# A change to a kernel

A Trainium2 kernel in raw Bass. Each change is traced through the code before it is run; then its result is given, and at the end why.

## The inputs

From the reference program:

~~~python
kernel_name = 'mk_gnn_preln_d2_gnn_r8_153af7'
~~~

The reference program's inputs, by name, type and shape:

~~~text
x: float32 [6250, 64]
src: int32 [200000]
dst: int32 [200000]
edge_type_8: int32 [200000]
L0_gnn_W1_1: float32 [64, 64]
L0_gnn_W2_1: float32 [64, 64]
L0_gnn_W1_2: float32 [64, 64]
L0_gnn_W2_2: float32 [64, 64]
L1_gnn_weight_r: float32 [8, 64, 64]
~~~

## The kernel

This version passes the check below. Parts that the changes do not touch are left out, as marked.

~~~python
from contextlib import ExitStack
import concourse.bass as bass
from concourse import mybir
P = 128
F32 = mybir.dt.float32
BF16 = mybir.dt.bfloat16
F16 = mybir.dt.float16
I32 = mybir.dt.int32
U32 = mybir.dt.uint32
ALU = mybir.AluOpType
ACT = mybir.ActivationFunctionType
X = mybir.AxisListType.X
EPS = 1e-5
BANK = 512
GROUP = 8
ROW = 32
GROUP_TILES = 3
PIECES = 3
WIN = 128
MARGIN = 62
PAIR_ROW = 16
UNIT = 16
UNITS = 3
UNIT_PAIRS = UNIT // 2
# ... lines 25 to 30 left out
    z.D = D
    z.R = R
    z.NB = -(-N // P)
# ... lines 34 to 45 left out
    z.KEYS = GROUP * z.NB
    z.STEP = 4
    z.SEG = -(-N // BANK)
    z.ITERS = (z.NP + P // 2) // (P + UNITS * UNIT)
    z.DENSE = z.ITERS * P - P // 2
    z.PAIR_BLOCK = z.DENSE // P
    z.PAIR_BLOCKS = z.NB - z.PAIR_BLOCK
    z.PB = P // 2
    z.PKEYS = 2 * R * z.NB
# ... lines 55 to 143 left out
def prepare(nc, z, m, d, sem):
# ... lines 145 to 156 left out
    pair_hot, pair_counted, pair_copied, pair_total, total_copied, pair_prefix = (sem(f"pairs_{n}") for n in (
# ... lines 158 to 161 left out
    with ExitStack() as ctx:
        sb = lambda n, s, t: ctx.enter_context(nc.sbuf_tensor(n, s, t))
# ... lines 164 to 167 left out
        low, key = sb("low_f", edge, F32), sb("key_f", edge, F32)
        dst, src, idx = sb("dst_f", edge, F32), sb("src_f", edge, F32), sb("row_f", edge, F32)
        centre = sb("centre", edge, F32)
        pair_key = low_i[:, :].bitcast(F32)
# ... lines 172 to 198 left out
        with nc.Block() as block:
            @block.sync
            def _(sp):
# ... lines 202 to 215 left out
                for f in range(2):
                    rows = bass.AP(d.scr.tensor, f * z.SCR, [[ROW, z.TROWS], [1, P]])
# ... lines 218 to 222 left out
                for i, f in enumerate((0, 2)):
                    rows = bass.AP(d.scr.tensor, f * z.SCR + z.PBASE * PAIR_ROW, [[PAIR_ROW, z.PROWS], [1, P]])
# ... lines 225 to 260 left out
            def _(t):
                t.wait_ge(counted, 1)
                for h in range(heads):
                    mm = t.matmul(p_cnt[0:z.NB, 0:z.GB], hot_hi[:, h, :], hot_mid[:, h, :],
# ... lines 265 to 273 left out
                for h in range(z.PHEADS):
                    mm = t.matmul(p_cnt[0:z.PB, 128:128 + z.NB], hot_pair[h // H2][:, h % H2, :], hot_block[:, h, :],
# ... lines 276 to 285 left out
                for n, (f, t0, cntt) in enumerate(flat_groups):
# ... lines 287 to 289 left out
                    for j in range(cntt):
                        mm = t.transpose(turn[n % 4][:, j * z.Q:(j + 1) * z.Q], what[:, (t0 + j) * P:(t0 + j + 1) * P],
                                         m.ident[0:z.Q, 0:z.Q])
                    mm.then_inc(flat_made, 1)
                for k in range(z.CT // 4):
# ... lines 295 to 299 left out
                    for f in range(2):
                        for j in range(4):
                            at = (f * 4 + j) * z.NB
                            mm = t.transpose(turn[(len(flat_groups) + k) % 4][:, at:at + z.NB],
# ... lines 304 to 306 left out
            def _(v):
# ... lines 308 to 422 left out
                for n, (f, t0, cntt) in enumerate(flat_groups):
                    v.wait_ge(flat_made, n + 1)
                    from_ = turn[n % 4][:, 0:cntt * z.Q].rearrange("p (j q) -> p q j", j=cntt)
                    at = lambda b: b[:, :].rearrange("p (q t) -> p q t", t=z.QT)[:, :, t0:t0 + cntt]
# ... lines 427 to 447 left out
def build(nc, z, m, d, sem):
    low_hot, key_hot, group_made, pair_copied = (sem(n) for n in (
# ... lines 450 to 454 left out
    with ExitStack() as ctx:
        sb = lambda n, s, t: ctx.enter_context(nc.sbuf_tensor(n, s, t))
        low = sb("low_hot_buf", [P, 2, P, 12], BF16)
        keys = sb("key_hot_buf", [P, 2, 12, z.KEYS], BF16)
        a_buf = sb("a_buf", [P, pairs, 2, z.KEYS], BF16)
        bank = [ctx.enter_context(nc.psum_tensor(f"pair{i}", [P, 2, BANK], F32)) for i in range(2)]
        degree = ctx.enter_context(nc.psum_tensor("degree", [P, BANK], F32))
        general = general_buffers(nc, z, ctx, "deg")
        gsem = general_run(m, sem, 0)
        with nc.Block() as block:
# ... lines 465 to 486 left out
            def _(t):
# ... lines 488 to 490 left out
                with t.Else():
# ... lines 492 to 494 left out
                    def degrees_of(q):
                        for c in range(2):
                            mm = t.matmul(degree[:, 0:z.KEYS], m.ident16[:, :], a_buf[:, q, c, :],
                                          start=False, stop=False)
                        return mm
                    with t.Fori(0, z.NB) as b:
                        for q in range(pairs):
                            t.wait_ge(pair_copied, pairs * b + (q + 1))
                            for c in range(2):
# ... lines 504 to 507 left out
                                for j in range(GROUP_TILES):
                                    at = g * GROUP_TILES + j
                                    mm = t.matmul(bank[q % 2][:, c, 0:z.KEYS], low[:, at // 12 % 2, :, at % 12],
# ... lines 511 to 538 left out
            def _(sp):
# ... lines 540 to 542 left out
                with sp.Else():
                    sp.sem_inc(stored[0], 16)
                    sp.sem_inc(stored[1], 16)
                    flat = a_buf[:, :, :, :].rearrange("p q c k -> p (q c k)")
# ... lines 547 to 556 left out
    it.hot = sem("general_hot")
    it.index = sem("general_index")
    it.used = sem("general_used")
# ... lines 560 to 569 left out
    it.rows = [sem(f"general_rows{run}{j}") for j in range(8 if run > 0 else 0)]
    g = m.general
    it.hot, it.index, it.used, it.summed, it.moved = g.hot, g.index, g.used, g.summed, g.moved
    it.staged, it.turned, it.placed, it.own = g.staged, g.turned, g.placed, g.own
    return it
def general_buffers(nc, z, ctx, tag):
    sb = lambda n, s, t: ctx.enter_context(nc.sbuf_tensor(f"{n}_{tag}", s, t))
    it = Named()
    it.rows = sb("general_rows", [P, 8, z.D + 1], F32)
    it.hot = sb("general_hot", [P, 8, BANK], F32)
    it.index = sb("general_index", [P, 8], U32)
    it.place = sb("general_place", [P, z.TILES], F32)
    it.sums = sb("general_sums", [z.D + 1, z.SEG * BANK], F32)
    it.stage = sb("general_stage", [z.D + 1, P], F32)
    it.acc = ctx.enter_context(nc.psum_tensor(f"general_acc_{tag}", [P, BANK], F32))
    it.turn = ctx.enter_context(nc.psum_tensor(f"general_turn_{tag}", [P, BANK], F32))
# ... lines 586 to 588 left out
def general_vector(v, z, m, w, s, kind):
    groups = z.TILES // 8
    p0, b0 = s.run * z.SEG, s.run * z.NB
# ... lines 592 to 599 left out
    before = s.own.n
# ... lines 601 to 614 left out
    with v.Fori(0, z.NB) as b:
        v.wait_ge(s.turned, b + (b0 + 1))
        if kind == "degree":
            v.tensor_copy(m.deg_out[:, bass.ds(b, 1)], w.turn[:, 0:1]).then_inc(s.placed, 1)
        else:
            if kind == "sum":
                v.tensor_copy(m.deg_in[:, bass.ds(b, 1)], w.turn[:, z.D:z.D + 1])
            v.tensor_copy(m.s[:, bass.ds(b, 1), :].rearrange("p b f -> p (b f)"), w.turn[:, 0:z.D]).then_inc(s.placed, 1)
    v.wait_ge(s.placed, b0 + z.NB + 1)
def general_tensor(t, z, m, w, s, kind):
    groups = z.TILES // 8
    p0, b0 = s.run * z.SEG, s.run * z.NB
    R = general_width(z, kind)
    if s.run == 0:
        t.sem_inc(s.used, 1)
        t.sem_inc(s.placed, 1)
    with t.Fori(0, z.SEG) as p:
        t.wait_ge(s.moved, p + (p0 + s.run + 1))
        t.nop(nofuse=True)
        t.matmul(w.acc[0:R, :], m.zeros[0:1, 0:R], m.zeros[0:1, :], start=True, stop=False)
        with t.Fori(0, groups) as i:
            t.wait_ge(s.hot, p * groups + i + (p0 * groups + 1))
            t.nop(nofuse=True)
            if kind != "degree":
                for j in range(8):
                    t.wait_ge(s.rows[j], (p * groups + i) * 16 + 16)
                    t.nop(nofuse=True)
            for j in range(8):
                rows = m.ones[:, 0:1] if kind == "degree" else w.rows[:, j, 0:R]
                mm = t.matmul(w.acc[0:R, :], rows, w.hot[:, j, :], start=False, stop=False)
            mm.then_inc(s.used, 1)
        t.matmul(w.acc[0:R, :], m.zeros[0:1, 0:R], m.zeros[0:1, :], start=False, stop=True).then_inc(s.summed, 1)
    with t.Fori(0, z.NB) as b:
        t.wait_ge(s.placed, b + (b0 + 1))
        t.wait_ge(s.staged, b + (b0 + 1))
        t.nop(nofuse=True)
        t.transpose(w.turn[:, 0:R], w.stage[0:R, :], m.ident[0:R, 0:R]).then_inc(s.turned, 1)
def general_scalar(a, z, m, w, s, kind):
    groups = z.TILES // 8
    p0, b0 = s.run * z.SEG, s.run * z.NB
    R = general_width(z, kind)
    if kind != "degree":
        index = m.src_index if kind == "sum" else m.row_index
        with a.Fori(0, z.SEG) as p:
            with a.Fori(0, groups) as i:
                a.wait_ge(s.used, p * groups + i + (p0 * groups + 1))
                a.copy(w.index[:, :], index[:, bass.ds(8 * i, 8)]).then_inc(s.index, 1)
    a.wait_ge(s.moved, (s.run + 1) * (z.SEG + 1))
    with a.Fori(0, z.NB) as b:
        a.wait_ge(s.placed, b + (b0 + 1))
        a.copy(w.stage[0:R, :], w.sums[0:R, bass.ds(P * b, P)]).then_inc(s.staged, 1)
def general_gpsimd(g, z, m, d, w, s, kind):
    if kind == "degree":
        g.nop(nofuse=True)
# ... lines 669 to 672 left out
    with g.Fori(0, z.SEG) as p:
        with g.Fori(0, groups) as i:
            g.wait_ge(s.index, p * groups + i + (i0 + 1))
            g.nop(nofuse=True)
            for j in range(8):
                g.indirect_dma_start(w.rows[:, j, 0:z.D], None, table,
                                     bass.IndirectOffsetOnAxis(ap=w.index[:, j:j + 1], axis=0)).then_inc(s.rows[j], 16)
def parts(nc, z, m, d, sem, layer):
# ... lines 681 to 709 left out
def aggregate(nc, z, m, d, sem, layer):
# ... lines 711 to 713 left out
    with ExitStack() as ctx:
        a_in = ctx.enter_context(nc.sbuf_tensor(f"a_in{layer}", [P, 3, z.GB * z.KEYS], BF16))
        bank = [ctx.enter_context(nc.psum_tensor(f"sums{layer}{i}", [P, BANK], F32)) for i in range(3)]
        general = general_buffers(nc, z, ctx, f"sum{layer}")
# ... lines 718 to 725 left out
        with nc.Block() as block:
# ... lines 727 to 739 left out
            def _(t):
                bad = t.value_load(m.flag[0:1, 0:1], min_val=0, max_val=1024)
                with t.If(bad > 0):
                    general_tensor(t, z, m, general, gsem, "sum")
                with t.Else():
                    t.sem_inc(blocks_made, 3)
                    t.sem_inc(sums_out, 3)
                    def products(b, i, u):
                        t.wait_ge(loaded[u], 16 * i + 16)
                        t.wait_ge(sums_out, b + 1)
                        for k in range(z.NB):
                            mm = t.matmul(bank[u][:, 0:cols], a_in[:, u, k::z.NB], m.parts[:, k, :],
                                          start=(k == 0), stop=(k == z.NB - 1))
                        mm.then_inc(blocks_made, 1)
                    over_blocks(t, products)
            @block.vector
            def _(v):
                bad = v.value_load(m.flag[0:1, 0:1], min_val=0, max_val=1024)
                with v.If(bad > 0):
                    general_vector(v, z, m, general, gsem, "sum")
                with v.Else():
                    def sums(b, i, u):
# ... lines 762 to 775 left out
            def _(a):
                bad = a.value_load(m.flag[0:1, 0:1], min_val=0, max_val=1024)
                with a.If(bad > 0):
                    general_scalar(a, z, m, general, gsem, "sum")
# ... lines 780 to 783 left out
            def _(g):
                bad = g.value_load(m.flag[0:1, 0:1], min_val=0, max_val=1024)
                with g.If(bad > 0):
                    general_gpsimd(g, z, m, d, general, gsem, "sum")
CHUNK = 7
HALVES = ((0, 4), (4, 3))
def convolve(nc, z, m, d, sem, layer):
    uv_ready, turned, uvt_ready, made, used, step = (sem(f"{n}{layer}") for n in (
        "uv_ready", "uv_turned", "uvt_ready", "conv_made", "conv_used", "conv_step"))
    assert z.NB % CHUNK == 0 and 2 * z.D == P
    with ExitStack() as ctx:
        sb = lambda n, s: ctx.enter_context(nc.sbuf_tensor(n, s, F32))
        uv = [sb(f"uv{layer}{i}", [P, n, 2, z.D]) for i, (_, n) in enumerate(HALVES)]
        ds_ = [sb(f"di_s{layer}{i}", [P, n, z.D]) for i, (_, n) in enumerate(HALVES)]
        uvt = [sb(f"uvt{layer}{i}", [P, n * P]) for i, (_, n) in enumerate(HALVES)]
        tb = [ctx.enter_context(nc.psum_tensor(f"uv_turn{layer}{i}", [P, BANK], F32)) for i in range(2)]
        ob = [ctx.enter_context(nc.psum_tensor(f"conv_out{layer}{i}", [P, BANK], F32)) for i in range(2)]
        with nc.Block() as block:
            @block.vector
            def _(v):
                steps = 8
                with v.Fori(0, z.NB // CHUNK) as i:
# ... lines 806 to 811 left out
                    for h, (b0, n) in enumerate(HALVES):
                        at = bass.ds(CHUNK * i + b0, n)
                        v.wait_ge(turned, 2 * i + (h + 1))
                        did(v.tensor_tensor(ds_[h][:, :, :], m.s[:, at, :], bcast(m.di[:, at], 2, [P, n, z.D]), ALU.mult))
                        did(v.tensor_tensor(uv[h][:, :, 0, :], ds_[h][:, :, :], m.h[:, at, :], ALU.add))
                        did(v.tensor_tensor(uv[h][:, :, 1, :], ds_[h][:, :, :], m.h[:, at, :], ALU.mult))
                        v.sem_inc(uv_ready, 1)
                    for h, (b0, n) in enumerate(HALVES):
                        at = bass.ds(CHUNK * i + b0, n)
                        v.wait_ge(made, 2 * i + (h + 1))
                        out = ob[h][:, 0:n * z.D].rearrange("p (b f) -> p b f", b=n)
                        if layer == 0:
                            did(v.tensor_scalar(m.h[:, at, :], out, 0.0, None, ALU.max))
                        else:
                            did(v.tensor_tensor(m.x[:, at, :], out, m.x[:, at, :], ALU.add))
                        v.sem_inc(used, 1)
            @block.tensor
            def _(t):
                t.sem_inc(turned, 2)
                t.sem_inc(used, 2)
                t.sem_inc(uvt_ready, 2)
                with t.Fori(0, z.NB // CHUNK) as i:
                    for h, (b0, n) in enumerate(HALVES):
                        t.wait_ge(uv_ready, 2 * i + (h + 1))
                        t.wait_ge(uvt_ready, 2 * i + (h + 1))
                        for j in range(n):
                            mm = t.transpose(tb[h][:, j * P:(j + 1) * P], uv[h][:, j, :, :].rearrange("p k f -> p (k f)"),
                                             m.ident[:, :])
                        mm.then_inc(turned, 1)
                    for h, (b0, n) in enumerate(HALVES):
                        t.wait_ge(uvt_ready, 2 * i + (h + 3))
                        t.wait_ge(used, 2 * i + (h + 1))
                        for j in range(n):
                            mm = t.matmul(ob[h][:, j * z.D:(j + 1) * z.D], uvt[h][:, j * P:(j + 1) * P],
                                          m.w12[:, layer, :], start=True, stop=True)
                        mm.then_inc(made, 1)
            @block.scalar
            def _(a):
                with a.Fori(0, z.NB // CHUNK) as i:
                    for h, (b0, n) in enumerate(HALVES):
                        a.wait_ge(turned, 2 * i + (h + 3))
                        a.copy(uvt[h][:, :], tb[h][:, 0:n * P]).then_inc(uvt_ready, 1)
def norm_again(nc, z, m, d, sem):
    landed, turned, patterns = sem("pair_rows_landed"), sem("pairs_turned"), sem("pair_patterns")
    per = BANK // z.PB
    banks = -(-z.PAIR_BLOCKS // per)
    with ExitStack() as ctx:
        sb = lambda n, s: ctx.enter_context(nc.sbuf_tensor(n, s, F32))
        got = sb("pair_got", [z.PB, z.PAIR_BLOCKS, 2, P])
        offset = sb("pair_offset", [P, z.PAIR_BLOCKS * z.PB])
        rest = sb("rest2", [P, z.NB, z.D])
        turn = [[ctx.enter_context(nc.psum_tensor(f"pair_turn{f}{i}", [P, BANK], F32)) for i in range(banks)]
                for f in range(2)]
        with nc.Block() as block:
            @block.gpsimd
            def _(g):
                g.wait_ge(m.pair_rows_out, 32)
                for b in range(z.PAIR_BLOCKS):
                    g.indirect_dma_start(got[:, b, :, :].rearrange("p f e -> p (f e)"), None,
                                         d.pair_rows.rearrange("r f e -> r (f e)"),
                                         bass.IndirectOffsetOnAxis(ap=m.pair_row[:, b:b + 1], axis=0)).then_inc(landed, 16)
                g.iota(offset[:, :], pattern=[[z.PKEYS, z.PAIR_BLOCKS * z.PB]], base=z.PKEYS * z.PB * z.PAIR_BLOCK,
                       channel_multiplier=0, allow_small_or_imprecise_dtypes=True).then_inc(patterns, 1)
            @block.tensor
            def _(t):
                t.wait_ge(landed, 16 * z.PAIR_BLOCKS)
                for f in range(2):
                    for b in range(z.PAIR_BLOCKS):
                        mm = t.transpose(turn[f][b // per][:, b % per * z.PB:(b % per + 1) * z.PB], got[:, b, f, :],
                                         m.ident[0:z.PB, 0:z.PB])
                mm.then_inc(turned, 1)
            @block.vector
            def _(v):
# ... lines 885 to 889 left out
                n = z.PAIR_BLOCKS * z.PB
                c.did(v.memset(m.pair_low[:, n:], 0.0))
                c.did(v.memset(m.pair_key[:, n:], -1.0))
                for i in range(banks):
                    a, w = i * BANK, min(BANK, n - i * BANK)
                    c.did(v.tensor_copy(m.pair_low[:, a:a + w], turn[0][i][:, 0:w]))
                    c.did(v.tensor_tensor(m.pair_key[:, a:a + w], turn[1][i][:, 0:w], offset[:, a:a + w], ALU.subtract))
# ... lines 897 to 901 left out
def relation_table(nc, z, m, d, sem):
# ... lines 903 to 906 left out
    with ExitStack() as ctx:
        sb = lambda n, s: ctx.enter_context(nc.sbuf_tensor(n, s, F32))
        hs = [sb(f"hs{i}", [P, n, z.D]) for i, (_, n) in enumerate(HALVES)]
        ht = [sb(f"ht{i}", [z.D, n * P]) for i, (_, n) in enumerate(HALVES)]
        tab = [sb(f"tab{i}", [P, n, RF]) for i, (_, n) in enumerate(HALVES)]
        tb = [ctx.enter_context(nc.psum_tensor(f"h_turn{i}", [P, BANK], F32)) for i in range(2)]
        bank = [ctx.enter_context(nc.psum_tensor(f"table{i}", [P, BANK], F32)) for i in range(4)]
        with nc.Block() as block:
            @block.tensor
            def _(t):
                for s, n in ((turned, 2), (ht_ready, 2), (by_scalar, 2), (by_vector, 1)):
                    t.sem_inc(s, n)
                with t.Fori(0, z.NB // CHUNK) as i:
                    for h, (b0, n) in enumerate(HALVES):
                        t.wait_ge(staged, 2 * i + (h + 1))
                        t.wait_ge(ht_ready, 2 * i + (h + 1))
                        t.nop(nofuse=True)
                        for j in range(n):
                            mm = t.transpose(tb[h][0:z.D, j * P:(j + 1) * P], hs[h][:, j, :], m.ident[:, :])
                        mm.then_inc(turned, 1)
                    for h, (b0, n) in enumerate(HALVES):
                        t.wait_ge(ht_ready, 2 * i + (h + 3))
                        for j in range(n):
                            at = b0 + j
                            if at % 2 == 0:
                                t.wait_ge(by_scalar, 4 * i + (at // 2 + 1))
                            else:
                                t.wait_ge(by_vector, 3 * i + (at // 2 + 1))
                            t.matmul(bank[at % 4][:, 0:RF], ht[h][:, j * P:(j + 1) * P],
# ... lines 936 to 938 left out
            def _(a):
                with a.Fori(0, z.NB // CHUNK) as i:
                    for h, (b0, n) in enumerate(HALVES):
                        a.wait_ge(turned, 2 * i + (h + 1))
                        a.copy(hs[h][:, :, :], m.h[:, bass.ds(CHUNK * i + b0, n), :]).then_inc(staged, 1)
                    for h, (b0, n) in enumerate(HALVES):
                        a.wait_ge(stored[h], 16 * i + 16)
                        for j in range(n):
                            if (b0 + j) % 2 == 0:
                                a.wait_ge(block_made, CHUNK * i + (b0 + j + 1))
                                a.copy(tab[h][:, j, :], bank[(b0 + j) % 4][:, 0:RF]).then_inc(by_scalar, 1)
            @block.vector
            def _(v):
                with v.Fori(0, z.NB // CHUNK) as i:
                    for h, (b0, n) in enumerate(HALVES):
                        v.wait_ge(turned, 2 * i + (h + 3))
                        v.tensor_copy(ht[h][:, :], tb[h][0:z.D, 0:n * P]).then_inc(ht_ready, 1)
                    for h, (b0, n) in enumerate(HALVES):
                        v.wait_ge(stored[h], 16 * i + 16)
                        for j in range(n):
                            if (b0 + j) % 2 == 1:
                                v.wait_ge(block_made, CHUNK * i + (b0 + j + 1))
                                v.tensor_copy(tab[h][:, j, :], bank[(b0 + j) % 4][:, 0:RF]).then_inc(by_vector, 1)
            @block.sync
            def _(sp):
# ... lines 964 to 966 left out
                with sp.Fori(0, z.NB // CHUNK) as i:
                    for h, (b0, n) in enumerate(HALVES):
                        sp.wait_ge(by_scalar, 4 * i + (2 + 2 * (h + 1)))
                        sp.nop(nofuse=True)
                        sp.wait_ge(by_vector, 3 * i + (1 + 2 + h))
                        sp.nop(nofuse=True)
                        sp.dma_start(table[:, bass.ds(CHUNK * i + b0, n), :], tab[h][:, :, :]).then_inc(stored[h], 16)
                for h in range(2):
                    sp.wait_ge(stored[h], 16 * (z.NB // CHUNK + 1))
GATHERS = 8
SLOTS = 4
BATCH = 4
def relate(nc, z, m, d, sem):
    index_ready, hot_ready, used, added = (sem(f"relate_{n}") for n in ("index", "hot", "used", "added"))
    rows_in = [sem(f"relation_rows_in{k}") for k in range(SLOTS)]
    staged, turned, placed = (sem(f"relate_{n}") for n in ("staged", "turned", "placed"))
    batch_made, pair_made, pair_copied, unit_used, unit_reduced = (sem(f"dense_{n}") for n in (
        "hot_made", "pair_made", "pair_copied", "unit_used", "unit_reduced"))
    units_turned, turned_copied, weighted, dense_placed = (sem(f"dense_{n}") for n in (
        "turned", "turned_copied", "weighted", "placed"))
    span = z.STEP * (GATHERS - 1) + WIN
    PAIRS = UNITS * UNIT_PAIRS
    BATCHES = PAIRS // BATCH
# ... lines 990 to 1012 stand in the diff
        tb = bank
        gsem = general_run(m, sem, 3)
        with nc.Block() as block:
            @block.scalar
            def _(a):
                bad = a.value_load(m.flag[0:1, 0:1], min_val=0, max_val=1024)
                with a.If(bad > 0):
                    general_scalar(a, z, m, general, gsem, "relation")
                with a.Else():
# ... lines 1022 to 1055 stand in the diff
                    a.wait_ge(dense_placed, z.ITERS + 2)
                    a.copy(sums[:, DCOL - P // 2:DCOL], sums[:, z.DENSE - P // 2 + MARGIN:z.DENSE + MARGIN])\
                     .then_inc(dense_placed, 1)
                    a.wait_ge(dense_placed, z.ITERS + 3)
                    for first, last, at in ((0, z.PAIR_BLOCK, MARGIN), (z.PAIR_BLOCK, z.NB, DCOL - z.DENSE)):
# ... lines 1061 to 1067 stand in the diff
                bad = g.value_load(m.flag[0:1, 0:1], min_val=0, max_val=1024)
                with g.If(bad > 0):
                    general_gpsimd(g, z, m, d, general, gsem, "relation")
                with g.Else():
                    table = d.t_table.rearrange("n r f -> (n r) f")
                    with g.Fori(0, z.ITERS) as i:
                        for k in range(SLOTS):
                            g.wait_ge(index_ready, SLOTS * i + (k + 1))
                            g.nop(nofuse=True)
                            for j in range(GATHERS):
                                g.indirect_dma_start(rows[:, k, j, :], None, table,
                                                     bass.IndirectOffsetOnAxis(ap=index[:, k, j:j + 1], axis=0)
                                                     ).then_inc(rows_in[k], 16)
            @block.vector
            def _(v):
                bad = v.value_load(m.flag[0:1, 0:1], min_val=0, max_val=1024)
                with v.If(bad > 0):
                    general_vector(v, z, m, general, gsem, "relation")
                with v.Else():
                    def pair_hots(i, n):
                        at = PAIRS * i + (z.PB // 2 + BATCH * n)
                        v.tensor_tensor(low[:, n % 2, :, :], m.iota_low[:, :, 0:BATCH],
                                        bcast(m.pair_low[:, bass.ds(at, BATCH)], 1, [P, P, BATCH]), ALU.is_equal)
                        for j in range(BATCH):
                            ins = v.tensor_scalar(keys[:, n % 2, j, :], m.iota_keys[:, :],
                                                  m.pair_key[:, bass.ds(at + j, 1)], None, ALU.is_equal)
                        ins.then_inc(batch_made, 1)
                    def batch(i, n):
                        v.wait_ge(pair_made, PAIRS * i + BATCH * (n - 1))
                        pair_hots(i, n)
                    def window_hots(i, k):
                        v.wait_ge(used, SLOTS * i + (k + 1))
                        v.tensor_tensor(hot[:, k % 2, :, :], bcast(m.iota_row[:, 0:WIN], 1, [P, GATHERS, WIN]),
                                        bcast(m.in_window[:, bass.ds(GATHERS * (SLOTS * i + k), GATHERS)], 2,
                                              [P, GATHERS, WIN]), ALU.is_equal).then_inc(hot_ready, 1)
                    def add_window(i, k):
                        v.wait_ge(used, SLOTS * i + (k + 3))
                        v.wait_ge(added, SLOTS * i + (k + 2))
# ... lines 1106 to 1138 stand in the diff
                            v.tensor_copy(m.s[:, bass.ds(CHUNK * i + b0, n), :],
                                          tb[h][:, 0:n * z.D].rearrange("p (b f) -> p b f", b=n)).then_inc(placed, 1)
            @block.tensor
            def _(t):
                bad = t.value_load(m.flag[0:1, 0:1], min_val=0, max_val=1024)
# ... lines 1144 to 1168 stand in the diff
                        t.matmul(bank[k % 2][0:z.D, 0:span], m.zeros[0:1, 0:z.D], m.zeros[0:1, 0:span],
                                 start=True, stop=False)
                        t.wait_ge(hot_ready, SLOTS * i + (k + 1))
                        t.wait_ge(rows_in[k], 16 * GATHERS * i + 16 * GATHERS)
                        t.nop(nofuse=True)
                        for j in range(GATHERS):
                            mm = t.matmul(bank[k % 2][0:z.D, z.STEP * j:z.STEP * j + WIN], rows[:, k, j, :],
                                          hot[:, k % 2, j, :], start=False, stop=(j == GATHERS - 1))
                        mm.then_inc(used, 1)
# ... lines 1178 to 1189 stand in the diff
                                          turned_sums[:, r::z.R], start=(r == 0), stop=(r == z.R - 1))
# ... lines 1191 to 1211 stand in the diff
                    t.sem_inc(turned, 2)
                    t.sem_inc(placed, 2)
                    with t.Fori(0, z.NB // CHUNK) as i:
                        for h, (b0, n) in enumerate(HALVES):
                            t.wait_ge(staged, 2 * i + (h + 1))
                            t.wait_ge(placed, 2 * i + (h + 1))
                            t.nop(nofuse=True)
                            for j in range(n):
                                mm = t.transpose(tb[h][:, j * z.D:(j + 1) * z.D], stage[h][:, j * P:(j + 1) * P],
                                                 m.ident[0:z.D, 0:z.D])
                            mm.then_inc(turned, 1)
def finish(nc, z, m, d, sem):
    ready, out_sem = sem("out_ready"), sem("out_stored")
    full = [P, z.NB, z.D]
    rem = z.N - (z.NB - 1) * P
    with nc.Block() as block:
        @block.vector
# ... lines 1229 to 1255 left out
def program(nc, x, src, dst, etype, w1_1, w2_1, w1_2, w2_2, w3, out, stop=None):
# ... lines 1257 to 1270 left out
    d.rows = dram("edge_rows", (z.TROWS, 2, P), F32)
    d.pair_rows = dram("pair_rows", (z.PROWS, 2, P), F32)
    d.a = dram("adjacency", (z.NB, P, z.GB * z.KEYS), BF16)
    d.g_table = dram("g_rows", (z.NP, z.D), F32)
    d.t_table = dram("relation_rows", (z.NP, z.R, z.D), F32)
    with ExitStack() as ctx:
        sb = lambda n, s, t: ctx.enter_context(nc.sbuf_tensor(n, s, t))
# ... lines 1278 to 1281 left out
        m.general = general_semaphores(sem)
# ... lines 1283 to 1287 left out
        m.low = sb("low", [P, z.NB * z.CT], BF16)
# ... lines 1289 to 1294 left out
        m.deg_in = sb("deg_in", [P, z.NB], F32)
        m.do = sb("do", [P, z.NB], F32)
        m.di = sb("di", [P, z.NB], F32)
        m.stat = sb("stat", [P, 4, z.NB], F32)
        m.w12 = sb("w12", [P, 2, z.D], F32)
        m.w3 = sb("w3", [z.D, z.R, z.D], F32)
        m.iota_row = sb("iota_row", [P, BANK], F32)
        m.iota_part = sb("iota_part", [P, 1], F32)
        m.iota_keys = sb("iota_keys", [P, z.PKEYS], F16)
        m.pair_row = sb("pair_row", [z.PB, z.PAIR_BLOCKS], U32)
        m.iota_low = sb("iota_low", [P, P, 12], BF16)
        m.ident = sb("ident", [P, P], F32)
        m.ident16 = sb("ident16", [P, P], BF16)
        m.before = sb("before", [P, P], F32)
        m.zeros = sb("zeros", [P, BANK], F32)
        m.ones = sb("ones", [P, 1], F32)
        m.ones16 = sb("ones16", [P, 1, 2], BF16)
# ... lines 1312 to 1319 stand in the diff
            later,
            lambda: build(nc, z, m, d, sem),
            lambda: parts(nc, z, m, d, sem, 0),
            lambda: aggregate(nc, z, m, d, sem, 0),
            lambda: convolve(nc, z, m, d, sem, 0),
            lambda: parts(nc, z, m, d, sem, 1),
            lambda: aggregate(nc, z, m, d, sem, 1),
            lambda: convolve(nc, z, m, d, sem, 1),
            lambda: norm_again(nc, z, m, d, sem),
            lambda: relation_table(nc, z, m, d, sem),
            lambda: relate(nc, z, m, d, sem),
            lambda: finish(nc, z, m, d, sem),
        ]
        for stage in stages[:stop]:
            stage()
        return m
_INS = ["x", "src", "dst", "edge_type_8", "L0_gnn_W1_1", "L0_gnn_W2_1", "L0_gnn_W1_2", "L0_gnn_W2_2",
# ... lines 1337 to 1350 left out
~~~

## The check

Each version is built for the chip and then run in the instruction-level simulator with its race detector on. The run must end, and the outputs must be finite and agree with the reference within bounds. A version can fail by a data race, a semaphore race, a deadlock, NaN or inf, wrong values, a read of memory that it has not written, or a refusal by the build. The simulator fills memory that was never written with NaN and refuses most reads of bytes that still belong to an earlier tile. The race detector takes semaphore waits and drains, with what follows from them, as order. Queue order serves between TensorE's matmuls and transposes, except in the row-tile case below; on another engine it does not order a compute instruction's write after an earlier compute instruction's read, whatever the distance. It also counts as data races, when nothing orders them, two engines on one PSUM bank and 32-partition quadrant, reads included; two matmuls from different row tiles of one tiling mode into one bank and quadrant; and two Pool instructions in which different Q7 cores both read or both write the same 16 partitions, the cores being counted from each operand's start partition. A wait on an engine's compute instruction covers its earlier compute instructions. Most reads of SBUF or PSUM bytes last written under another tensor's name are refused, padding included.

## Change 1, to the kernel above

~~~diff
--- before.py
+++ after.py
@@ -990,23 +990,26 @@
     NEW = UNITS * UNIT
     DCOL = z.STEP * SLOTS * GATHERS * z.ITERS + 2 * P
     parts_cols = PIECES * z.D
-    assert SLOTS * GATHERS * z.STEP == P and span + z.DENSE + P // 2 <= DCOL - P // 2 - NEW + NEW
+    assert SLOTS * GATHERS * z.STEP == P and z.DENSE + P // 2 + span <= DCOL
     assert DCOL + NEW * z.ITERS <= z.SEG * BANK and z.PAIR_BLOCK % CHUNK == 0
     with ExitStack() as ctx:
         sb = lambda n, s, t: ctx.enter_context(nc.sbuf_tensor(n, s, t))
         general = general_buffers(nc, z, ctx, "relation")
         index = sb("relate_index", [P, SLOTS, GATHERS], U32)
-        rows = sb("relate_rows", [P, SLOTS, GATHERS, z.D], F32)
-        hot = general.hot[:, 0:2 * GATHERS * WIN // BANK, :].rearrange("p a b -> p (a b)")\
-                     .rearrange("p (k j w) -> p k j w", k=2, j=GATHERS)
+        flat = general.hot[:, :, :].rearrange("p a b -> p (a b)")
+        hots, gathered = 2 * GATHERS * WIN, SLOTS * GATHERS * z.D
+        hot = flat[:, 0:hots].rearrange("p (k j w) -> p k j w", k=2, j=GATHERS)
+        rows = flat[:, hots:hots + gathered].rearrange("p (k j f) -> p k j f", k=SLOTS, j=GATHERS)
         sums = general.sums[0:z.D, :]
         low = sb("pair_low_hot", [P, 2, P, BATCH], BF16)
         keys = sb("pair_key_hot", [P, 2, BATCH, z.PKEYS], BF16)
         a_buf = [m.s[:, :, :].rearrange("p b f -> p (b f)").bitcast(BF16),
-                 sb("unit_a", [P, UNIT_PAIRS * z.PKEYS], BF16)[:, :]]
-        per_relation = sb("unit_sums", [P, UNITS, z.D], F32)
-        turned_sums = sb("unit_sums_turned", [z.D, UNITS * P], F32)
-        stage = [sb(f"relate_stage{i}", [z.D, n * P], F32) for i, (_, n) in enumerate(HALVES)]
+                 *(sb(f"unit_a{i}", [P, UNIT_PAIRS * z.PKEYS], BF16)[:, :] for i in (1, 2))]
+        halves, turned_cols = CHUNK * P, UNITS * P
+        stage = [general.place[0:z.D, b0 * P:(b0 + n) * P] for b0, n in HALVES]
+        turned_sums = general.place[0:z.D, halves:halves + turned_cols]
+        per_relation = general.place[:, halves + turned_cols:halves + turned_cols + UNITS * z.D]\
+                              .rearrange("p (u f) -> p u f", u=UNITS)
         bank = [ctx.enter_context(nc.psum_tensor(f"window{i}", [P, BANK], F32)) for i in range(2)]
         pair_bank = [ctx.enter_context(nc.psum_tensor(f"pair_bank{i}", [P, 2, BANK], F32)) for i in range(2)]
         unit_bank, tail_bank = general.turn, general.acc
@@ -1022,34 +1025,42 @@
                     def next_index(i, k):
                         a.copy(index[:, k, :], m.row_index[:, bass.ds(GATHERS * (SLOTS * i + k), GATHERS)])\
                          .then_inc(index_ready, 1)
-                    def copy_unit(i, u):
-                        if u != 1:
-                            a.wait_ge(unit_used, UNITS * i + (1 if u == 0 else 2))
-                        for p in range(u * UNIT_PAIRS, (u + 1) * UNIT_PAIRS):
+                    def copy_pairs(i, first, last):
+                        for p in range(first, last):
                             a.wait_ge(pair_made, PAIRS * i + (p + 1))
                             at = p % UNIT_PAIRS * z.PKEYS
-                            a.copy(a_buf[u % 2][:, at:at + z.PKEYS].rearrange("p (c k) -> p c k", c=2),
+                            a.copy(a_buf[p // UNIT_PAIRS % UNITS][:, at:at + z.PKEYS].rearrange("p (c k) -> p c k", c=2),
                                    pair_bank[p % 2][:, :, 0:z.KEYS]).then_inc(pair_copied, 1)
+                    def buffer_free(i, u):
+                        a.wait_ge(unit_used, UNITS * i + u)
                     def copy_turned(i):
                         a.wait_ge(units_turned, i + 1)
-                        a.copy(turned_sums[:, :], tail_bank[0:z.D, 0:UNITS * P]).then_inc(turned_copied, 1)
+                        a.copy(turned_sums, tail_bank[0:z.D, 0:UNITS * P]).then_inc(turned_copied, 1)
                     def place(i):
                         a.wait_ge(weighted, i + 1)
                         a.copy(sums[:, bass.ds(NEW * i + (DCOL - NEW), NEW)],
                                tail_bank[0:z.D, UNITS * P:UNITS * P + NEW]).then_inc(dense_placed, 1)
                     for k in range(SLOTS):
                         next_index(0, k)
+                    copy_pairs(0, 0, UNIT_PAIRS)
                     with a.Fori(0, z.ITERS) as i:
-                        copy_unit(i, 0)
+                        buffer_free(i, 1)
+                        copy_pairs(i, UNIT_PAIRS, 2 * UNIT_PAIRS)
                         copy_turned(i)
-                        for k in range(SLOTS):
-                            a.wait_ge(used, SLOTS * i + (k + 3))
-                            next_index(i + 1, k)
-                            if k == 0:
-                                copy_unit(i, 1)
-                                place(i)
-                            if k == 1:
-                                copy_unit(i, 2)
+                        a.wait_ge(used, SLOTS * i + 3)
+                        next_index(i + 1, 0)
+                        buffer_free(i, 2)
+                        copy_pairs(i, 2 * UNIT_PAIRS, 2 * UNIT_PAIRS + BATCH)
+                        a.wait_ge(used, SLOTS * i + 4)
+                        next_index(i + 1, 1)
+                        copy_pairs(i, 2 * UNIT_PAIRS + BATCH, 3 * UNIT_PAIRS)
+                        place(i)
+                        a.wait_ge(used, SLOTS * i + 5)
+                        next_index(i + 1, 2)
+                        buffer_free(i, 3)
+                        copy_pairs(i, 3 * UNIT_PAIRS, 4 * UNIT_PAIRS)
+                        a.wait_ge(used, SLOTS * i + 6)
+                        next_index(i + 1, 3)
                     copy_turned(z.ITERS)
                     place(z.ITERS)
                     a.wait_ge(added, SLOTS * z.ITERS + 2)
@@ -1061,7 +1072,7 @@
                         with a.Fori(first // CHUNK, last // CHUNK) as i:
                             for h, (b0, n) in enumerate(HALVES):
                                 a.wait_ge(turned, 2 * i + (h + 1))
-                                a.copy(stage[h][:, :], sums[:, bass.ds(P * (CHUNK * i + b0) + at, n * P)])\
+                                a.copy(stage[h], sums[:, bass.ds(P * (CHUNK * i + b0) + at, n * P)])\
                                  .then_inc(staged, 1)
             @block.gpsimd
             def _(g):
@@ -1106,33 +1117,34 @@
                         at = sums[:, bass.ds(z.STEP * GATHERS * (SLOTS * i + k), span)]
                         v.tensor_tensor(at, bank[k % 2][0:z.D, 0:span], at, ALU.add).then_inc(added, 1)
                     def reduce_unit(i, u):
-                        v.wait_ge(unit_used, UNITS * i + (u + 2))
-                        at = u % 2 * parts_cols
+                        v.wait_ge(unit_used, UNITS * i + (u + 3))
                         v.tensor_reduce(per_relation[:, u, :],
-                                        unit_bank[:, at:at + parts_cols].rearrange("p (k f) -> p f k", k=PIECES),
+                                        unit_bank[:, 0:parts_cols].rearrange("p (k f) -> p f k", k=PIECES),
                                         X, ALU.add).then_inc(unit_reduced, 1)
                     v.memset(sums[:, 0:DCOL - P // 2], 0.0).then_inc(added, 2)
                     v.memset(per_relation[:, :, :], 0.0).then_inc(unit_reduced, 1)
                     pair_hots(0, 0)
                     pair_hots(0, 1)
+                    batch(0, 2)
+                    batch(0, 3)
                     with v.Fori(0, z.ITERS) as i:
                         window_hots(i, 0)
-                        batch(i, 2)
-                        add_window(i, 0)
-                        batch(i, 3)
                         window_hots(i, 1)
                         batch(i, 4)
                         batch(i, 5)
                         reduce_unit(i, 0)
-                        add_window(i, 1)
+                        add_window(i, 0)
                         window_hots(i, 2)
                         batch(i, 6)
-                        add_window(i, 2)
+                        add_window(i, 1)
+                        window_hots(i, 3)
                         batch(i, 7)
                         reduce_unit(i, 1)
-                        window_hots(i, 3)
+                        add_window(i, 2)
+                        batch(i, 8)
+                        batch(i, 9)
+                        reduce_unit(i, 2)
                         add_window(i, 3)
-                        reduce_unit(i, 2)
                     with v.Fori(0, z.NB // CHUNK) as i:
                         for h, (b0, n) in enumerate(HALVES):
                             v.wait_ge(turned, 2 * i + (h + 3))
@@ -1144,25 +1156,28 @@
                 with t.If(bad > 0):
                     general_tensor(t, z, m, general, gsem, "relation")
                 with t.Else():
-                    def build_unit(i, u):
-                        for p in range(u * UNIT_PAIRS, (u + 1) * UNIT_PAIRS):
-                            if p % BATCH == 0:
-                                t.wait_ge(batch_made, BATCHES * i + (p // BATCH + 1))
-                            t.wait_ge(pair_copied, PAIRS * i + (p + 1))
-                            for c in range(2):
-                                mm = t.matmul(pair_bank[p % 2][:, c, 0:z.KEYS], low[:, p // BATCH % 2, :, p % BATCH],
-                                              keys[:, p // BATCH % 2, p % BATCH, c * z.KEYS:(c + 1) * z.KEYS],
-                                              start=True, stop=True)
-                            mm.then_inc(pair_made, 1)
-                    def use_unit(i, u):
-                        t.wait_ge(pair_copied, PAIRS * i + ((u + 1) * UNIT_PAIRS + 2))
-                        if u != 1:
-                            t.wait_ge(unit_reduced, UNITS * i + (1 if u == 0 else 2))
-                        at = u % 2 * parts_cols
-                        for k in range(z.NB):
-                            mm = t.matmul(unit_bank[:, at:at + parts_cols], a_buf[u % 2][:, k::z.NB],
-                                          m.parts[:, k, 0:parts_cols], start=(k == 0), stop=(k == z.NB - 1))
-                        mm.then_inc(unit_used, 1)
+                    def build_pair(i, p):
+                        if p % BATCH == 0:
+                            t.wait_ge(batch_made, BATCHES * i + (p // BATCH + 1))
+                        t.wait_ge(pair_copied, PAIRS * i + (p + 1))
+                        for c in range(2):
+                            mm = t.matmul(pair_bank[p % 2][:, c, 0:z.KEYS], low[:, p // BATCH % 2, :, p % BATCH],
+                                          keys[:, p // BATCH % 2, p % BATCH, c * z.KEYS:(c + 1) * z.KEYS],
+                                          start=True, stop=True)
+                        mm.then_inc(pair_made, 1)
+                    def build_under_use(i, u, first, last):
+                        if first == 0:
+                            t.wait_ge(unit_reduced, UNITS * i + (u + 1))
+                        each = -(-z.NB // UNIT_PAIRS)
+                        for q in range(first, last):
+                            build_pair(i, (u + 1) * UNIT_PAIRS + q)
+                            if q == 0:
+                                t.wait_ge(pair_copied, PAIRS * i + ((u + 1) * UNIT_PAIRS + 2))
+                            for k in range(q * each, min((q + 1) * each, z.NB)):
+                                mm = t.matmul(unit_bank[:, 0:parts_cols], a_buf[u][:, k::z.NB],
+                                              m.parts[:, k, 0:parts_cols], start=(k == 0), stop=(k == z.NB - 1))
+                        if last == UNIT_PAIRS:
+                            mm.then_inc(unit_used, 1)
                     def sum_group(i, k):
                         t.wait_ge(added, SLOTS * i + (k + 1))
                         t.nop(nofuse=True)
@@ -1178,12 +1193,13 @@
                     def turn_units(i):
                         t.wait_ge(unit_reduced, UNITS * i + 1)
                         t.nop(nofuse=True)
+                        t.wait_ge(dense_placed, i + 1)
+                        t.nop(nofuse=True)
                         for u in range(UNITS):
                             mm = t.transpose(tail_bank[0:z.D, u * P:(u + 1) * P], per_relation[:, u, :], m.ident[:, :])
                         mm.then_inc(units_turned, 1)
                     def weigh(i):
                         t.wait_ge(turned_copied, i + 1)
-                        t.wait_ge(dense_placed, i + 1)
                         t.nop(nofuse=True)
                         for r in range(z.R):
                             mm = t.matmul(tail_bank[0:z.D, UNITS * P:UNITS * P + NEW], m.w3[:, r, :],
@@ -1191,21 +1207,21 @@
                         mm.then_inc(weighted, 1)
                     t.sem_inc(used, 2)
                     t.sem_inc(pair_copied, 2)
-                    t.sem_inc(unit_used, 1)
+                    t.sem_inc(unit_used, 2)
                     t.sem_inc(dense_placed, 1)
+                    for p in range(UNIT_PAIRS):
+                        build_pair(0, p)
                     with t.Fori(0, z.ITERS) as i:
-                        build_unit(i, 0)
+                        build_under_use(i, 0, 0, UNIT_PAIRS)
                         turn_units(i)
                         sum_group(i, 0)
-                        build_unit(i, 1)
+                        build_under_use(i, 1, 0, BATCH)
+                        sum_group(i, 1)
+                        build_under_use(i, 1, BATCH, UNIT_PAIRS)
                         weigh(i)
-                        sum_group(i, 1)
-                        use_unit(i, 0)
-                        build_unit(i, 2)
                         sum_group(i, 2)
-                        use_unit(i, 1)
+                        build_under_use(i, 2, 0, UNIT_PAIRS)
                         sum_group(i, 3)
-                        use_unit(i, 2)
                     turn_units(z.ITERS)
                     weigh(z.ITERS)
                     t.wait_ge(added, SLOTS * z.ITERS + 2)
@@ -1312,8 +1328,8 @@
         m.flag = sb("flag", [1, 1], I32)
         def later():
             m.parts = sb("parts", [P, z.NB, PIECES * z.D + 1], BF16)
-            m.pair_low = sb("pair_low", [P, z.PAIR_BLOCKS * z.PB + UNIT_PAIRS], BF16)
-            m.pair_key = sb("pair_keys", [P, z.PAIR_BLOCKS * z.PB + UNIT_PAIRS], F32)
+            m.pair_low = sb("pair_low", [P, z.PAIR_BLOCKS * z.PB + 2 * UNIT_PAIRS], BF16)
+            m.pair_key = sb("pair_keys", [P, z.PAIR_BLOCKS * z.PB + 2 * UNIT_PAIRS], F32)
         stages = [
             lambda: constants(nc, z, m, sem),
             lambda: prepare(nc, z, m, d, sem),
~~~

### Trace

1. The diff in order.
   - Asserts: the `span` bound is rewritten.
   - Buffers: `rows` and `hot` become views of `general.hot`. `a_buf` grows to three entries. `stage`, `turned_sums` and `per_relation` become views of `general.place`.
   - Scalar: `copy_unit` becomes `copy_pairs` plus `buffer_free` on `unit_used`, with a prologue copy and a new loop order.
   - Vector: `reduce_unit` waits `u + 3` and always reads columns 0:192 of `unit_bank`. Batches 2 and 3 move before the loop, and batches 4 to 9 sit inside.
   - Tensor: `build_under_use` replaces `build_unit` and `use_unit`. The `dense_placed` wait moves into `turn_units`, and the `unit_used` seed becomes 2.
   - `m.pair_low` and `m.pair_key` gain 8 columns.

2. Sizes. `turned_sums[:, r::z.R]` must give NEW = 48 columns from 384, so R = 8. 2·D = P gives D = 64. The asserts on CHUNK and the columns fit NB = 49, ITERS = 36, PAIR_BLOCK = 35, PAIR_BLOCKS = 14: NP = 6272 and 176·36 − 64 = 6272. These numbers are used below. KEYS = 392 and PKEYS = 784.

3. Do the views fit? `flat` has 8·512 = 4096 columns. `hots` is 2·8·128 = 2048 and `gathered` is 4·8·64 = 2048, which fills it exactly without overlap. In `general.place` the stage takes 896, `turned_sums` 384 and `per_relation` 192, 1472 in all, against z.TILES. The line that sets TILES is left out, so this stays open. `a_buf[0]` needs 8·784 = 6272 bf16, and `m.s` holds 49·64·2 = 6272.

4. Space. One extra `unit_a` is 12544 bytes. The removed tensors are 8192 + 768 + 1536 + 3584 = 14080 bytes. The stage shrinks; the longer-lived pair arrays grow by 48 bytes.

5. Pair reads. The last vector batch is i = 35, n = 9: at = 24·35 + 32 + 36 = 908, ending at 912. The tensor has 14·64 + 16 = 912 columns, and `norm_again` memsets from n = 896 to the end. In bounds and written.

6. Does three-way buffering hold? `unit_used` is seeded with 2, so after use (i, u) it is 3i + u + 3.
   - `buffer_free(i, 1)` needs 3i + 1, reached after use (i−1, 1).
   - `buffer_free(i, 2)` needs 3i + 2, reached after use (i−1, 2).
   - `buffer_free(i, 3)` needs 3i + 3, reached after use (i, 0), whose buffer 0 is then refilled.
   At i = 0 the first two pass on the seed. Each write waits for the reader of its own buffer.

7. Pair banks and hot buffers. `build_pair` waits `pair_copied` ≥ 24i + p + 1; with the seed of 2, pair p − 2 is copied, and that is the same `p % 2` bank. `batch(i, n)` waits `pair_made` ≥ 24i + 4(n − 1), so batch n − 2 has been consumed. The unit wait `(u + 1) * UNIT_PAIRS + 2` covers all eight copies of unit u.

8. Does `mm` carry the right increment? `each` = ceil(49/8) = 7, so q = 0..6 covers k = 0..48 and q = 7 has none. `mm` stays the k = 48 matmul, since `build_pair` has its own local `mm`. For unit 1, split at BATCH = 4, q = 4..6 still sets it in the second call.

9. `unit_bank`. `unit_reduced` is 1 after the memset and 3i + u + 2 after reduce (i, u). `build_under_use` waits 3i + u + 1, the preceding unit's reduction. The reduce waits `unit_used` ≥ 3i + u + 3, its own unit. PE writes and Vector reads of this bank alternate.

10. Does the first trip run? PE builds pairs 0..7, Scalar copies them, and Vector makes batches 2 and 3 on `pair_made` 4 and 8. In the loop PE makes pairs 8..15 with batches 2 and 3 while Scalar copies into buffer 1. Use (0, 0) lifts `unit_used` to 3. PE then turns the units and sums group 0 (`used` 3). Vector makes batches 4 and 5 on 12 and 16, reduces unit 0, and adds window 0. Unit 1's reduction wait of 2 is met. Batch 6 needs 20, batch 7 needs 24, and batches 8 and 9 need 28 and 32, all made by pairs up to 31. Scalar's waits on `used` 3, 4, 5, 6 follow sum groups 0 to 3. No cycle appears.

11. `tail_bank`. `turn_units(i)` now waits `dense_placed` ≥ i + 1, so `place(i − 1)` has read the bank before PE writes it. `copy_turned` and `place` follow their PE producers through `units_turned` and `weighted`, and `weigh` waits `turned_copied`. PE and Scalar do not meet there.

12. `per_relation`: who holds the next reduction back until the transposes have read it? The reader is `t.transpose(..., per_relation[:, u, :], ...)` in `turn_units(i)`. It waits `unit_reduced` ≥ 3i + 1, so it is meant to read the three sums of trip i − 1. The writer is `reduce_unit(i, 0)`, into `per_relation[:, 0, :]`. It waits `unit_used` ≥ 3i + 3. The old order put `use_unit(i, 0)` after `turn_units(i)`, so that count implied the transposes were done. The new order is `build_under_use(i, 0, 0, UNIT_PAIRS)` and then `turn_units(i)`, so the increment comes before the transposes.

13. Could another Vector wait close it? Before `reduce_unit(i, 0)` in trip i, Vector waits `used` ≥ 4i + 1 and 4i + 2 (groups of trip i − 1) and `pair_made` ≥ 24i + 12 and 24i + 16 (pairs up to 15). All these increments come from PE instructions before `turn_units(i)`. `units_turned` is waited on by Scalar only, and nothing from Scalar reaches Vector here. `add_window(i, 0)`, which waits on group (i, 0), comes after the reduction. Nothing orders the pair.

14. Numbers. At i = 0, `unit_used` reaches 3 at use (0, 0); Vector may write columns 0:64 of `per_relation` while PE's transpose for u = 0 reads the memset zeros. At i = 1, count 6 releases the write while PE reads trip 0's unit 0. The wait `unit_reduced` ≥ 4 in `turn_units(1)` is already met by trip 0, so it does not exclude the new write at 5. The pair is a PE read and a Vector write of the same SBUF bytes. The Trainium skill's overview says engines run in parallel and synchronise only through semaphores, and calls unsynced access to the same memory a hazard.

15. The end. Scalar's last `copy_pairs` writes `m.s`. Later Scalar copies raise `staged`, PE turns, and Vector writes `m.s` after `turned`, so those accesses are ordered. `turn_units(z.ITERS)` has no reduction after it.

16. Weighing. The views, counts and buffers close, except for the unseen TILES. The `per_relation` reuse is unordered from the first trip on every schedule. On an unlucky schedule it would also give wrong sums, but the detector meets the unordered pair first. The forecast is a data race between `turn_units(i)` and `reduce_unit(i, 0)`.

Verdict before the run: it fails with a data race (chance of passing: 4 in 100).

### Result

The version failed with a data race.

~~~text
RaceCondition: Single-core race (core 0)
WRITE(general_place_relation) without proper synchronization with prior op READ(general_place_relation) which is PE instruction #8657, but this WRITE is only synchronized with PE instructions through #8656.
Prior Instruction I-5302 :  PE Matmult out=[dt.float32@general_acc_relation_set:[[512, 64], [1, 128]]] in=[dt.float32@ident_set:[[128, 128], [1, 128]], dt.float32@general_place_relation_set+1280:[[1568, 128], [1, 64]]] start_tensor_calc=True stop_tensor_calc=True is_transpose=True tile_size=(128, 64) tile_position=(0, 0) 
Current Instruction I-4824 : DVE TensorReduce wait:S[dense_unit_used]>=R[DVE_tmp_4821] out=[dt.float32@general_place_relation_set+1280:[[1568, 128], [1, 64]]] in=[dt.float32@general_turn_relation_set:[[512, 128], [1, 64], [64, 3]]] op=AluOpType.add axis=AxisListType.X  update:S[dense_unit_reduced]++1
~~~

## Trying a fix

Steps 12 and 13 found it: PE #8657 is the transpose reading `per_relation[:, 0, :]` at 896 + 384 = 1280; I-4824, `reduce_unit(i, 0)`, is covered only through #8656. Vector must wait for `units_turned` i + 1; that keeps the new PE order.

~~~diff
--- before.py
+++ after.py
@@ -1133,4 +1133,5 @@
                         batch(i, 4)
                         batch(i, 5)
+                        v.wait_ge(units_turned, i + 1)
                         reduce_unit(i, 0)
                         add_window(i, 0)
~~~

`units_turned` reaches i + 1 on the last transpose of `turn_units(i)`, so all three reads precede the reductions of trip i. The transposes need only `unit_reduced` 3i + 1 and `dense_placed` i + 1, both from work of trip i − 1 or the seeds, so the wait closes no cycle. PE alone raises the count, in order. A second race hidden behind the first remains the main risk; the other printed counts close. Chance of passing: 88 in 100.

The patched version passed the check.

The run confirms that this wait suffices for the detector; the patched version was not run on a chip. The patch cures the fault and gives up only the overlap of `reduce_unit(i, 0)` with the transposes. "Vector must wait" is too strong: issuing `turn_units(i)` before `build_under_use(i, 0, 0, UNIT_PAIRS)` would also order them. "need only" omits PE queue order, which puts that call first, with copies of trip i and batches made in trip i − 1 or before the loop; none of these needs Vector work behind the added wait, so no cycle closes.

## Why change 1 failed

The deciding rule is in the stated check and in the message: a wait on a compute instruction covers it and its engine's earlier compute instructions, not later ones. The passing kernel issued `turn_units(i)` before `use_unit(i, 0)`, so waiting for the use covered the transposes. The Trainium skill's overview says engines run in parallel, ordered only by semaphores. A chip could therefore transpose new sums in place of the previous trip's.

The trace in hindsight. The forecast was right, and by the real cause. Steps 12 and 13 decided it, and their counts hold on recounting. In step 13, "nothing from Scalar reaches Vector here" is too wide: `pair_made` follows PE's waits on `pair_copied`, but those copies stand before `copy_turned(i)` in Scalar's queue, so the conclusion stands. Step 1 is wrong on `hot`, which was already a view of `general.hot`; only `rows` became one, and nothing rests on that.

Step 3 left z.TILES open because its line is left out. The row of 1568 columns in the message settles it, since the views need 1472. The clean run of the patched version supports the closures of steps 5 to 11 and 15 in the simulator.

To carry over. When a change moves a consumer's read behind the semaphore increment that releases the buffer's next writer, recheck whether any wait of that writer still covers the read.
